# A change to a kernel

A Trainium2 kernel in raw Bass. Each change is traced through the code before it is run; then its result is given, and at the end why.

## The inputs

The reference program's inputs, by name, type and shape:

~~~text
L0_attn_x: float32 [32, 256, 128]
L0_attn_wq: float32 [128, 1024]
L0_attn_wk_down: float32 [128, 64]
L0_attn_wv_down: float32 [128, 64]
L0_attn_wk_up: float32 [32, 128]
L0_attn_wv_up: float32 [32, 128]
L0_attn_wo: float32 [1024, 128]
L0_ffn_g1: float32 [128]
L0_ffn_be1: float32 [128]
L0_ffn_mix_w: float32 [128, 128]
L0_ffn_mix_b: float32 [128]
L0_ffn_g2: float32 [128]
L0_ffn_be2: float32 [128]
L0_ffn_router_w: float32 [128, 8]
L0_ffn_w1: float32 [8, 128, 512]
L0_ffn_b1: float32 [8, 512]
L0_ffn_w2: float32 [8, 512, 128]
L0_ffn_b2: float32 [8, 128]
~~~

## The kernel

This version passes the check below. Parts that the changes do not touch are left out, as marked.

~~~python
from contextlib import ExitStack
import concourse.bass as bass
from concourse import mybir
F32 = mybir.dt.float32
I32 = mybir.dt.int32
U32 = mybir.dt.uint32
F32R = mybir.dt.float32r
BF16 = mybir.dt.bfloat16
ALU = mybir.AluOpType
ACT = mybir.ActivationFunctionType
AX = mybir.AxisListType
P = 128
EPS = 1e-5
MASKED = -1e30
NOWHERE = 1e6
HEADS = 8
GROUPS = 2
REP = HEADS // GROUPS
LAT = 32
EXPERTS = 8
BLOCK = 2 * P
ROW = 132
ACT_HEADS = (0, 2, 4, 6)
PROJECT_SLOTS = (0, 2, 3, 4, 5, 6, 7)
class Item:
    def __init__(self, group, off, count, size=4):
        self.group, self.off, self.count, self.size = group, off, count, size
        self.parity, self.slot = off % 2, off % 4
    def shift(self, d):
        return Item(self.group, self.off + d, self.count, self.size)
    def pair_shift(self, d):
        return Item(self.group, self.off // 2 + d, self.count // 2, self.size // 2)
    def exists(self):
        return not isinstance(self.group, int) or 0 <= self.size * self.group + self.off < self.count
    def n(self, per, k=0):
        return self.group * (self.size * per) + (self.off * per + k) if per else k
    def uses(self, per=16, ring=2):
        return self.group * (self.size // ring * per) + (self.off // ring + 1) * per
def wait(eng, sem, value):
    if not isinstance(value, int) or value > 0:
        eng.wait_ge(sem, value)
def wait_apart(eng, sem, value, apart):
    if not isinstance(value, int) or value > 0:
        eng.wait_ge(sem, value)
        eng.sem_inc(apart)
def in_fours(eng, count, step, before=1, after=1, first=1):
    for i in range(-before, 4 * first):
        step(Item(0, i, count))
    with eng.Fori(first, count // 4 - 1) as j:
        for off in range(4):
            step(Item(j, off, count))
    for i in range(count - 4, count + after):
        step(Item(0, i, count))
def build(nc, x, wq, wk_down, wv_down, wk_up, wv_up, wo, g1, be1, mix_w, mix_b, g2, be2, router_w, w1, b1, w2, b2, out):
    NB, T, D = x.shape
    F = w1.shape[2]
    FT = F // P
    QT = T // P
    assert D == P and QT == 2 and NB % 4 == 0 and FT == 4
    TILES = NB * QT
    SCALE = float(P) ** -0.5
    HB = HEADS
    x_t = x.rearrange("b (t p) d -> b p t d", p=P)
    out_t = out.rearrange("b (t p) d -> b p t d", p=P)
    TOKENS = NB * T
    REGION = TOKENS + BLOCK
    BLOCKS = 2 * TOKENS // BLOCK + EXPERTS
    SPARE = EXPERTS * REGION
    assert BLOCKS % 4 == 0
    queue_d = nc.dram_tensor("queue_scratch", [SPARE + EXPERTS * BLOCK, ROW], F32).ap()
    y_d = nc.dram_tensor("y_scratch", [2 * TOKENS, D], F32).ap()
    y_t = y_d.rearrange("(k b t p) d -> b p k t d", k=2, b=NB, p=P)
    with ExitStack() as ctx:
        stay, attention = ctx.enter_context(ExitStack()), ExitStack()
        def sb(name, shape, dt=F32, part=None):
            return (part or stay).enter_context(nc.sbuf_tensor(name, shape, dt))
        def sem(name):
            return ctx.enter_context(nc.semaphore(name))
        bank = [ctx.enter_context(nc.psum_tensor(f"bank{i}", [P, 512], F32)) for i in range(8)]
        SC, PT, YL, PA, PC = bank[0:2], bank[2], bank[3], bank[4:6], bank[6:8]
# ... lines 81 to 142 left out
        x1T = sb("x1T", [P, T], part=attention)
        x2 = sb("x2", [P, QT, D], part=attention)
        st2 = sb("st2", [P, QT, 6], part=attention)
        mv2 = sb("mv2", [P, QT, 2], part=attention)
        ve2 = sb("ve2", [P, QT], part=attention)
        r2 = sb("r2", [P, QT], part=attention)
        z2_all = sb("z2_all", [P, TILES, D], part=attention)
        z2 = sb("z2", [P, QT, D], part=attention)
        z2T = sb("z2T", [P, T], part=attention)
        logits = sb("logits", [P, 2, QT, EXPERTS], part=attention)
        RT = 2 * QT
        small = [P, RT, EXPERTS]
        shifted = sb("shifted", small, part=attention)
# ... lines 156 to 165 left out
        rank0 = sb("rank0", [P, RT], part=attention)
        rank1 = sb("rank1", [P, RT], part=attention)
        ranks = sb("ranks", [P, 2, RT, EXPERTS], part=attention)
        counts = sb("counts", [P, EXPERTS, RT], part=attention)
        totals = sb("totals", [P, EXPERTS, RT], part=attention)
        keep = sb("keep", [P, EXPERTS, RT], part=attention)
        base = sb("base", [P, EXPERTS], part=attention)
        place = sb("place", small, part=attention)
        picked = sb("picked", small, part=attention)
        slots = sb("slots", [P, 2, RT], U32, part=attention)
        first_expert = sb("first_expert", [P, RT], part=attention)
        stage = sb("stage", [P, RT, ROW], part=attention)
        steps_of = sb("steps_of", [P, TOKENS // BLOCK], part=attention)
        block_no = sb("block_no", [P, BLOCKS], part=attention)
        region = sb("region", [P, EXPERTS], part=attention)
        amount = sb("amount", [P, EXPERTS], part=attention)
        filled = sb("filled", [P, EXPERTS, TOKENS // BLOCK], part=attention)
        n_blocks = sb("n_blocks", [P, EXPERTS], part=attention)
# ... lines 184 to 205 left out
        r3 = sb("r3", [P, 2, QT])
        mr3 = sb("mr3", [P, QT])
        nb3 = sb("nb3", [P, 2, QT])
        o_sb = sb("o_sb", [P, 2, QT, D])
        names = ("w_in0 w_in1 w_in2 w_in3 w_in4 const_ready set_pe set_act set_dve xq_in0 xq_in1 xr_in0 xr_in1 "
                 "s1_pe s1_act s1_dve sc_done max_done exp_done pt_done pt_act pt_dve pv_done "
                 "a_pe a_act a_dve a_pool b_pe b_act b_dve b_pool r_pe r_act r_dve r_pool queued pads_sent "
                 "plan_dve apart_pool apart_pe apart_dve apart_sp xb_in0 xb_in1 xb_in2 xb_in3 t_done zt_done w1_moved up_done silu_done "
                 "down_done y_read dest_done y_sent0 y_sent1 y_sent2 y_sent3 yv_in0 yv_in1 fin_dve fin_pool fin_act o_out0 o_out1").split()
        S = {n: sem(n) for n in names}
        xq_in = [S["xq_in0"], S["xq_in1"]]
        xr_in = [S["xr_in0"], S["xr_in1"]]
        xb_in = [S[f"xb_in{i}"] for i in range(4)]
# ... lines 219 to 223 left out
        s1_pe, s1_act, s1_dve = S["s1_pe"], S["s1_act"], S["s1_dve"]
        sc_done, max_done, exp_done, pt_done, pv_done = (S[n] for n in "sc_done max_done exp_done pt_done pv_done".split())
        pt_act, pt_dve = S["pt_act"], S["pt_dve"]
        a_pe, a_act, a_dve, a_pool = (S[n] for n in "a_pe a_act a_dve a_pool".split())
        b_pe, b_act, b_dve, b_pool = (S[n] for n in "b_pe b_act b_dve b_pool".split())
        r_pe, r_act, r_dve, r_pool = (S[n] for n in "r_pe r_act r_dve r_pool".split())
        queued, pads_sent, plan_dve = S["queued"], S["pads_sent"], S["plan_dve"]
        t_done, zt_done, w1_moved, up_done = (S[n] for n in "t_done zt_done w1_moved up_done".split())
        silu_done, down_done, y_read, dest_done = (S[n] for n in "silu_done down_done y_read dest_done".split())
        fin_dve, fin_pool, fin_act = (S[n] for n in "fin_dve fin_pool fin_act".split())
        NA = len(ACT_HEADS)
        ND = HEADS - NA
        S1 = 7
        A_PE, A_ACT, A_DVE, A_POOL = 3, 2, 7, 9
        B_PE, B_ACT, B_DVE, B_POOL = 3, 2, 9, 4
        R_DVE, R_POOL = 30, 3
        PLAN = 15
        SET_DVE = 17
        CONSTS = 19
        LAG = dict(after=6, first=2)
        def copied(eng, b, h):
            if h in ACT_HEADS:
                wait(eng, pt_act, b.n(NA, sum(k <= h for k in ACT_HEADS)))
            else:
                wait(eng, pt_dve, b.n(ND, sum(k <= h and k not in ACT_HEADS for k in range(HEADS))))
        def lag(b, h, d):
            return b.shift((h - d) // HEADS), (h - d) % HEADS
        block = ctx.enter_context(nc.Block())
        @block.sync
        def _(sp):
# ... lines 254 to 268 left out
            def step(i):
                c, p = i.shift(1), i.shift(1).parity
                if c.exists():
                    wait(sp, s1_pe, c.n(S1, 1 - 2 * S1))
                    sp.dma_start(xq[:, p], x_t[dyn(c)]).then_inc(xq_in[p], 16)
                c, p = i, i.parity
                if c.exists():
                    wait(sp, a_dve, c.n(A_DVE, 3 - 2 * A_DVE))
                    sp.dma_start(xr[:, p], x_t[dyn(c)]).then_inc(xr_in[p], 16)
            def dyn(c):
                return c.n(1)
            sp.wait_ge(const_ready, CONSTS)
            for n in range(EXPERTS):
                sp.dma_start(queue_d[SPARE + n * BLOCK:SPARE + (n + 1) * BLOCK, :].rearrange("(m p) d -> p m d", p=P),
                             pad_rows[:]).then_inc(pads_sent, 16)
            in_fours(sp, NB, step, **LAG)
            sp.wait_ge(plan_dve, 1)
            for e in range(EXPERTS):
                end = sp.value_load(pads_i[0:1, e:e + 1], min_val=0, max_val=SPARE - BLOCK)
                sp.dma_start(queue_d[bass.ds(end, BLOCK), :].rearrange("(m p) d -> p m d", p=P),
                             pad_rows[:]).then_inc(pads_sent, 16)
            sp.wait_ge(pads_sent, 2 * EXPERTS * 16)
            sp.wait_ge(queued, 16 * 2 * TILES)
            sp.wait_ge(plan_dve, PLAN)
            def step(i):
                c, p = i, i.slot
                if c.exists():
                    row = sp.value_load(rows_i[0:1, bass.ds(c.n(1), 1)], min_val=0, max_val=SPARE + (EXPERTS - 1) * BLOCK)
                    wait_apart(sp, t_done, c.n(1, -3), S["apart_sp"])
                    wait_apart(sp, dest_done, c.n(2, -6), S["apart_sp"])
                    sp.dma_start(xb[:, p], queue_d[bass.ds(row, BLOCK), :].rearrange("(m p) d -> p m d", p=P)
                                 ).then_inc(xb_in[p], 16)
# ... lines 301 to 303 left out
            def step(i):
                c, p = i.shift(2), i.shift(2).parity
                if c.exists():
                    wait(sp, fin_dve, c.n(8, 4 - 16))
                    for k in range(2):
                        sp.dma_start(yv[:, p, k], y_t[dyn(c)][:, k]).then_inc(yv_in[p], 16)
                c, p = i.shift(-1), i.shift(-1).parity
                if c.exists():
                    wait(sp, fin_act, c.n(2, 2))
                    sp.dma_start(out_t[dyn(c)], o_sb[:, p]).then_inc(o_out[p], 16)
            in_fours(sp, NB, step, before=2, after=1)
            for p in range(2):
                sp.wait_ge(o_out[p], 16 * NB // 2)
        @block.gpsimd
        def _(pool):
            def const(ins):
                ins.then_inc(const_ready, 1)
            def ramp(t, pattern, start=0, by_row=0):
                const(pool.iota(t, pattern=pattern, base=start, channel_multiplier=by_row,
                                allow_small_or_imprecise_dtypes=True))
# ... lines 324 to 329 left out
            const(pool.memset(pad_rows[:], 0.0))
            const(pool.memset(keep[:], 1.0))
            const(pool.memset(ones8[:], 1.0))
            ramp(region[:], [[REGION, EXPERTS]])
            ramp(steps_of[:], [[BLOCK, TOKENS // BLOCK]])
            ramp(block_no[:], [[1, BLOCKS]])
            const(pool.memset(stage[:], 0.0))
            pool.wait_ge(const_ready, 13)
            const(pool.affine_select(out=ident[:], in_=ident[:], compare_op=ALU.not_equal, fill=1.0,
                                     base=0, pattern=[[-1, P]], channel_multiplier=1))
            const(pool.affine_select(out=mask_bf[:], in_=mask_bf[:], compare_op=ALU.is_ge, fill=MASKED,
                                     base=0, pattern=[[-1, P]], channel_multiplier=1))
            const(pool.affine_select(out=earlier[:], in_=earlier[:], compare_op=ALU.is_ge, fill=0.0,
                                     base=-1, pattern=[[1, P]], channel_multiplier=-1))
            const(pool.memset(pad_rows[:, :, D:D + 1], NOWHERE))
            ramp(stage[:, :, D], [[P, RT]], start=-RT * P, by_row=1)
            pool.wait_ge(const_ready, 18)
            pool.tensor_copy(ident_bf[:], ident[:]).then_inc(const_ready, 1)
            def wait(eng, sem, value):
                wait_apart(eng, sem, value, S["apart_pool"])
            def fetch(q):
                if not q.exists():
                    return
                wait(pool, queued, q.n(16 * 2 * RT))
                wait(pool, r_dve, q.n(R_DVE, R_DVE))
                pool.tensor_copy(stage[:, :, 0:D], z2_all[:, bass.ds(q.n(RT), RT), :]).then_inc(r_pool, 1)
                pool.tensor_scalar(stage[:, :, D], stage[:, :, D], float(RT * P), None, ALU.add,
                                   ALU.bypass).then_inc(r_pool, 1)
                pool.tensor_copy(stage[:, :, D + 1], first_expert[:]).then_inc(r_pool, 1)
                wait(pool, r_pool, q.n(R_POOL, R_POOL))
            def enqueue(q, which):
                if not q.exists():
                    return
                for n in which:
                    k, t = divmod(n, RT)
                    pool.indirect_dma_start(
                        out=queue_d, out_offset=bass.IndirectOffsetOnAxis(ap=slots[:, k, t:t + 1], axis=0),
                        in_=stage[:, t, :], in_offset=None, bounds_check=SPARE - 1, oob_is_err=False,
                    ).then_inc(queued, 16)
            def step(i):
                even = i.parity == 0
                q = i.pair_shift(-3)
                if even:
                    fetch(q)
                c = i.shift(-2)
                if c.exists():
                    wait(pool, b_dve, c.n(B_DVE, 6))
                    pool.tensor_scalar(ve2[:], mv2[:, :, 1], EPS, None, ALU.add, ALU.bypass).then_inc(b_pool, 1)
                    wait(pool, b_pool, c.n(B_POOL, 1))
                    pool.tensor_tensor(r2[:], ve2[:], half_neg[:], ALU.pow).then_inc(b_pool, 1)
                    pool.tensor_tensor(x12[:, bass.ds(c.n(QT), QT), :], x1[:], x2[:], ALU.add).then_inc(b_pool, 1)
                    wait(pool, b_dve, c.n(B_DVE, 8))
                    pool.tensor_copy(z2_all[:, bass.ds(c.n(QT), QT), :], z2[:]).then_inc(b_pool, 1)
                enqueue(q, range(0, 3) if even else range(6, 8))
                c = i.shift(-1)
                if c.exists():
                    wait(pool, a_dve, c.n(A_DVE, 7))
                    pool.tensor_scalar(ve1[:], mv1[:, :, 1], EPS, None, ALU.add, ALU.bypass).then_inc(a_pool, 1)
                    wait(pool, a_pool, c.n(A_POOL, 1))
                    pool.tensor_tensor(r1[:], ve1[:], half_neg[:], ALU.pow).then_inc(a_pool, 1)
                    wait(pool, b_pool, c.n(B_POOL))
                    pool.tensor_tensor(x1[:], a_sb[:], mv1[:, :, 0].unsqueeze(2).broadcast_to([P, QT, D]),
                                       ALU.subtract).then_inc(a_pool, 1)
                    wait(pool, a_pool, c.n(A_POOL, 3))
                    pool.tensor_tensor(x1[:], x1[:], r1[:].unsqueeze(2).broadcast_to([P, QT, D]),
                                       ALU.mult).then_inc(a_pool, 1)
                    wait(pool, a_pool, c.n(A_POOL, 4))
                    pool.tensor_tensor(x1c[:], x1[:], c1[:].unsqueeze(1).broadcast_to([P, QT, D]),
                                       ALU.add).then_inc(a_pool, 1)
                    pool.tensor_tensor(u1[:, 0], mv1[:, :, 1], r1[:], ALU.mult).then_inc(a_pool, 1)
                    wait(pool, a_pool, c.n(A_POOL, 6))
                    pool.tensor_tensor(u1[:, 1], u1[:, 0], r1[:], ALU.mult).then_inc(a_pool, 1)
                    wait(pool, a_pool, c.n(A_POOL, 7))
                    pool.tensor_scalar(u1[:, 2], u1[:, 1], EPS, None, ALU.add, ALU.bypass).then_inc(a_pool, 1)
                    wait(pool, a_pool, c.n(A_POOL, 8))
                    pool.tensor_tensor(rr1[:], u1[:, 2], half_neg[:], ALU.pow).then_inc(a_pool, 1)
                if even:
                    enqueue(q, range(3, 6))
            in_fours(pool, NB, step, **LAG)
            def step(i):
                c, p = i, i.slot
                if c.exists():
                    wait(pool, y_read, c.n(1, 1))
                    wait(pool, dest_done, c.n(2, 2))
                    for m in range(2):
                        pool.indirect_dma_start(
                            out=y_d, out_offset=bass.IndirectOffsetOnAxis(ap=dest[:, p, m:m + 1], axis=0),
                            in_=yb[:, p, m, :], in_offset=None, bounds_check=2 * TOKENS - 1, oob_is_err=False,
                        ).then_inc(y_sent[p], 16)
            in_fours(pool, BLOCKS, step, before=0, after=0)
            def step(i):
                c, p = i, i.parity
                if c.exists():
                    wait(pool, fin_dve, c.n(8, 8))
                    wait(pool, fin_act, c.n(2, -2))
                    pool.tensor_scalar(ve3[:], mv3[:, p, :, 1], EPS, None, ALU.add, ALU.bypass).then_inc(fin_pool, 1)
                    wait(pool, fin_pool, c.n(4, 1))
                    pool.tensor_tensor(r3[:, p], ve3[:], half_neg[:], ALU.pow).then_inc(fin_pool, 1)
                    wait(pool, fin_pool, c.n(4, 2))
                    pool.tensor_tensor(mr3[:], mv3[:, p, :, 0], r3[:, p], ALU.mult).then_inc(fin_pool, 1)
                    wait(pool, fin_pool, c.n(4, 3))
                    pool.tensor_scalar(nb3[:, p], mr3[:], -1.0, None, ALU.mult, ALU.bypass).then_inc(fin_pool, 1)
            in_fours(pool, NB, step, before=0, after=0)
        @block.tensor
        def _(pe):
# ... lines 435 to 481 left out
            def transpose_probs(b, h):
                wait(pe, exp_done, b.n(HB, h + 1))
                copied(pe, *lag(b, h, 1))
                for n in range(3):
                    ins = tr(PT[:, n * P:(n + 1) * P], probs[:, h % 4, n * P:(n + 1) * P], ident[:])
                ins.then_inc(pt_done, 1)
# ... lines 488 to 500 left out
            def s1(c, slot):
                if not c.exists() or slot not in PROJECT_SLOTS:
                    return
                k = PROJECT_SLOTS.index(slot)
                p, pa = c.parity, PA[(c.parity + k) % 2]
                wait(pe, s1_dve, c.n(S1, k - 1))
                if k == 0:
                    wait(pe, xq_in[p], c.uses())
                    for t in range(QT):
                        ins = tr(pa[:, t * P:(t + 1) * P], xq[:, p, t], ident[:])
                elif k == 6:
                    wait_apart(pe, s1_act, c.n(S1, 3), S["apart_pe"])
                    for t in range(QT):
                        for g in range(GROUPS):
                            o = (t * GROUPS + g) * LAT
                            ins = tr(pa[:, o:o + LAT], vT[96:128, g, t * P:(t + 1) * P], ident[96:128, 96:128])
                else:
                    hi, lo = (wkv_hi, wkv_lo) if k == 1 else (wq_hi, wq_lo)
                    rows = 4 * LAT if k == 1 else 3 * LAT
                    wait(pe, s1_dve, c.n(S1, 1))
                    for n in range(2):
                        j = n if k == 1 else 2 * (k - 2) + n
                        o = pa[0:rows, n * T:(n + 1) * T]
                        w_hi, w_lo = (w[:, j].rearrange("p r l -> p (r l)") for w in (hi, lo))
                        mm(o, w_hi, xT_hi[:], start=True, stop=False)
                        mm(o, w_hi, xT_lo[:], start=False, stop=False)
                        ins = mm(o, w_lo, xT_hi[:], start=False, stop=True)
                ins.then_inc(s1_pe, 1)
            def after(b, slot):
                c = b.shift(-1)
                if c.exists() and slot == 1:
                    wait(pe, a_act, c.n(A_ACT, 1))
                    wait(pe, b_act, c.n(B_ACT, 1 - B_ACT))
                    for g in range(GROUPS):
                        for t in range(QT):
                            ins = tr(PC[0][:, (g * QT + t) * P:(g * QT + t + 1) * P],
                                     recb[:, t, g * REP:(g + 1) * REP].rearrange("p h l -> p (h l)"), ident[:])
                    ins.then_inc(a_pe, 1)
                if c.exists() and slot == 4:
                    wait(pe, a_dve, c.n(A_DVE, 2))
                    for t in range(QT):
                        for g in range(GROUPS):
                            ins = mm(PC[0][:, t * P:(t + 1) * P], ylT[:, g, t * P:(t + 1) * P], wvo[:, g, :],
                                     start=g == 0, stop=g == GROUPS - 1)
                    ins.then_inc(a_pe, 1)
                if c.exists() and slot == 7:
                    wait(pe, a_pool, c.n(A_POOL, 4))
                    for t in range(QT):
                        ins = tr(PC[0][:, t * P:(t + 1) * P], x1[:, t], ident[:])
                    ins.then_inc(a_pe, 1)
                c = b.shift(-2)
                if c.exists() and slot == 1:
                    wait(pe, b_dve, c.n(B_DVE))
                    wait(pe, b_act, c.n(B_ACT, 1))
                    for t in range(QT):
                        ins = mm(PC[1][:, t * P:(t + 1) * P], x1T[:, t * P:(t + 1) * P], m1[:], start=True, stop=True)
                    ins.then_inc(b_pe, 1)
                q = b.pair_shift(-2)
                if q.exists() and b.parity == 1 and slot == 3:
                    wait(pe, r_dve, q.n(R_DVE, 17))
                    wait(pe, b_dve, b.shift(-2).n(B_DVE, 2) if b.shift(-2).exists() else 0)
                    hot = both_hot[:].rearrange("p t e -> p (t e)")
                    n = RT * EXPERTS
                    mm(PC[1][:, 0:n], earlier[:], hot, start=True, stop=True)
                    mm(PC[1][:, n:2 * n], ones_bf[:], hot, start=True, stop=True).then_inc(r_pe, 1)
                if c.exists() and slot == 4:
                    wait(pe, b_dve, c.n(B_DVE, 8))
                    q = b.pair_shift(-2)
                    wait(pe, r_dve, (q.n(R_DVE, 18) if b.parity == 1 else q.n(R_DVE, 18 - R_DVE)) if q.exists() or
                         b.parity == 0 else 0)
                    for t in range(QT):
                        ins = tr(PC[1][:, t * P:(t + 1) * P], z2[:, t], ident[:])
                    ins.then_inc(b_pe, 1)
                if c.exists() and slot == 6:
                    wait(pe, b_act, c.n(B_ACT, 2))
                    for t in range(QT):
                        ins = mm(PC[1][:, t * EXPERTS:(t + 1) * EXPERTS], z2T[:, t * P:(t + 1) * P], rg[:],
                                 start=True, stop=True)
                    ins.then_inc(b_pe, 1)
            def step(b):
                for h in range(HEADS):
                    bb, hh = lag(b, h, -1)
                    if bb.exists():
                        scores(bb, hh)
                    bb, hh = lag(b, h, 4)
                    if bb.exists():
                        values(bb, hh)
                    s1(b.shift(1), h)
                    after(b, h)
                    bb, hh = lag(b, h, 2)
                    if bb.exists():
                        transpose_probs(bb, hh)
# ... lines 593 to 595 left out
            def expert_of(eng, c):
                return eng.value_load(experts_i[0:1, bass.ds(c.n(1), 1)], min_val=0, max_val=EXPERTS - 1)
            def rows_to_columns(c):
                p = c.parity
                wait(pe, xb_in[c.slot], c.uses(ring=4))
                wait(pe, zt_done, c.n(1, -1))
                for m in range(2):
                    ins = tr(bank[6 + p][:, m * P:(m + 1) * P], xb[:, c.slot, m, 0:D], ident[:])
                ins.then_inc(t_done, 1)
            def up(c):
                p = c.parity
                wait(pe, zt_done, c.n(1, 1))
                wait(pe, w1_moved, c.n(1, 1))
                for f in range(FT):
                    if f % 2 == 0:
                        wait(pe, silu_done, c.n(FT, f + 2 - 2 * FT))
                    ins = mm(bank[2 * p + f // 2][:, (f % 2) * BLOCK:(f % 2 + 1) * BLOCK], w1_cur[:, p, f * P:(f + 1) * P],
                             zT[:, p], start=True, stop=True)
                    if f % 2:
                        ins.then_inc(up_done, 1)
            def down(c):
                p = c.parity
                e = expert_of(pe, c)
                wait(pe, silu_done, c.n(FT, FT))
                wait(pe, y_read, c.n(1, -1))
                for m in range(2):
                    for f in range(FT):
                        ins = mm(bank[4 + p][:, m * P:(m + 1) * P], hT[:, p, f, m * P:(m + 1) * P],
                                 w2_sb[:, bass.ds(e, 1), f, :].rearrange("p e d -> p (e d)"),
                                 start=f == 0, stop=f == FT - 1)
                ins.then_inc(down_done, 1)
            def step(i):
                if i.shift(1).exists():
                    rows_to_columns(i.shift(1))
                if i.exists():
                    up(i)
                if i.shift(-1).exists():
                    down(i.shift(-1))
            in_fours(pe, BLOCKS, step, before=1, after=1)
        @block.scalar
        def _(act):
# ... lines 637 to 645 left out
            def exps(b, h):
                p, bk = b.parity, SC[h % 2]
                wait(act, max_done, b.n(HB, h + 1))
                wait(act, pt_done, b.n(HB, h - 3))
                for t in range(QT):
                    ins = nc.scalar.activation(probs[:, h % 4, t * P:(t + 1 + t) * P], bk[:, t * T:t * T + (t + 1) * P],
                                               ACT.Exp, bias=negm[:, p, t, h:h + 1], accum_out=sums[:, p, t, h:h + 1])
                ins.then_inc(exp_done, 1)
            def copy_probs(b, h):
                if h in ACT_HEADS:
                    wait(act, pt_done, b.n(HB, h + 1))
                    wait(act, pv_done, b.n(HB, h - 3))
                    cp(probsT[:, h % 4, :], PT[:, 0:3 * P]).then_inc(pt_act, 1)
            def s1(c, slot):
                if not c.exists() or slot not in PROJECT_SLOTS:
                    return
                k = PROJECT_SLOTS.index(slot)
                p, pa = c.parity, PA[(c.parity + k) % 2]
                if k == 6:
                    return
                wait(act, s1_pe, c.n(S1, k + 1))
                if k == 0:
                    cp(xT_hi[:], pa[:, 0:T]).then_inc(s1_act, 1)
                elif k == 1:
                    cp(ks[0:96, p].rearrange("p g t -> p (g t)"), pa[0:96, :]).then_inc(s1_act, 1)
                    cp(vT[96:128].rearrange("p g t -> p (g t)"), pa[96:128, :]).then_inc(s1_act, 1)
                else:
                    j = 2 * (k - 2)
                    cp(qs[0:96, p, j:j + 2].rearrange("p h t -> p (h t)"), pa[0:96, :]).then_inc(s1_act, 1)
            def after(b, slot):
                c = b.shift(-2)
                if c.exists() and slot == 0:
                    wait(act, a_pe, c.n(A_PE, 3))
                    cp(x1T[:], PC[0][:, 0:T]).then_inc(b_act, 1)
                c = b.shift(-1)
                if c.exists() and slot == 0:
                    wait(act, a_dve, c.n(A_DVE, 1))
                    cp(recb[:], recips[:].unsqueeze(3).broadcast_to([P, QT, HEADS, LAT])).then_inc(a_act, 1)
                if c.exists() and slot == 2:
                    wait(act, a_pe, c.n(A_PE, 1))
                    cp(rs_sb[:].rearrange("p g t -> p (g t)"), PC[0][:, :]).then_inc(a_act, 1)
                c = b.shift(-2)
                if c.exists() and slot == 5:
                    wait(act, b_pe, c.n(B_PE, 2))
                    cp(z2T[:], PC[1][:, 0:T]).then_inc(b_act, 1)
                q = b.pair_shift(-2)
                if q.exists() and b.parity == 0 and slot == 2:
                    wait(act, r_dve, q.n(R_DVE, 2))
                    nc.scalar.activation(expd[:], shifted[:], ACT.Exp).then_inc(r_act, 1)
            def step(b):
                for h in range(HEADS):
                    bb, hh = lag(b, h, 3)
                    if bb.exists():
                        copy_probs(bb, hh)
                    bb, hh = lag(b, h, 1)
                    s1(bb.shift(1), hh)
                    if b.exists():
                        exps(b, h)
                    after(b, h)
            in_fours(act, NB, step, **LAG)
            def step(i):
                c, p = i.shift(1), i.shift(1).parity
                if c.exists():
                    wait(act, t_done, c.n(1, 1))
                    wait(act, up_done, c.n(2, -2))
                    cp(zT[:, p], bank[6 + p][:, 0:BLOCK]).then_inc(zt_done, 1)
                c, p = i, i.parity
                if c.exists():
                    for f in range(FT):
                        if f % 2 == 0:
                            wait(act, up_done, c.n(2, f // 2 + 1))
                        if f == 0:
                            wait(act, down_done, c.n(1, -1))
                        nc.scalar.activation(hT[:, p, f, :],
                                             bank[2 * p + f // 2][:, (f % 2) * BLOCK:(f % 2 + 1) * BLOCK],
                                             ACT.Silu, bias=w1_cur[:, p, F + f:F + f + 1]).then_inc(silu_done, 1)
            in_fours(act, BLOCKS, step, before=1, after=0)
            def step(i):
                c, p = i, i.parity
                if c.exists():
                    wait(act, fin_pool, c.n(4, 4))
                    wait(act, o_out[p], c.uses() - 16)
                    for t in range(QT):
                        nc.scalar.activation(o_sb[:, p, t], acc[:, p, t], ACT.Identity, bias=nb3[:, p, t:t + 1],
                                             scale=r3[:, p, t:t + 1]).then_inc(fin_act, 1)
            in_fours(act, NB, step, before=0, after=0)
        @block.vector
        def _(dve):
            v = nc.vector
            links = [0]
            def link(ins):
                links[0] += 1
                ins.then_inc(set_dve, 1)
                dve.wait_ge(set_dve, links[0])
# ... lines 740 to 767 left out
            def maxes(b, h):
                p, bk = b.parity, SC[h % 2]
                wait(dve, sc_done, b.n(HB, h + 1))
                for t in range(QT):
                    ins = v.tensor_reduce(negm[:, p, t, h:h + 1], bk[:, t * T:t * T + (t + 1) * P], axis=AX.X,
                                          op=ALU.max, negate=True)
                ins.then_inc(max_done, 1)
            def copy_probs(b, h):
                if h not in ACT_HEADS:
                    wait(dve, pt_done, b.n(HB, h + 1))
                    wait(dve, pv_done, b.n(HB, h - 3))
                    v.tensor_copy(probsT[:, h % 4, :], PT[:, 0:3 * P]).then_inc(pt_dve, 1)
            def s1(c, slot):
                if not c.exists() or slot not in PROJECT_SLOTS:
                    return
                k = PROJECT_SLOTS.index(slot)
                p, pa = c.parity, PA[(c.parity + k) % 2]
                if k == 0:
                    wait(dve, s1_act, c.n(S1, 1))
                    ins = v.tensor_tensor(xT_lo[:], pa[:, 0:T], xT_hi[:], ALU.subtract)
                elif k == 1:
                    wait(dve, s1_act, c.n(S1, 3))
                    low = ks[64:96, p].rearrange("p g t -> p (g t)")
                    ins = v.tensor_tensor(low, pa[64:96, :], low, ALU.subtract)
                elif k == 6:
                    wait(dve, s1_pe, c.n(S1, 7))
                    ins = v.tensor_copy(v_sb[:, p].rearrange("p t g l -> p (t g l)"), pa[:, 0:QT * GROUPS * LAT])
                else:
                    wait(dve, s1_act, c.n(S1, k + 2))
                    j = 2 * (k - 2)
                    low = qs[32:64, p, j:j + 2].rearrange("p h t -> p (h t)")
                    ins = v.tensor_tensor(low, pa[32:64, :], low, ALU.subtract)
                ins.then_inc(s1_dve, 1)
            def latents(b, slot):
                c = b.shift(-1)
                if c.exists() and slot == 3:
                    wait(dve, a_act, c.n(A_ACT, 2))
                    wait(dve, pv_done, c.n(HB, HEADS))
                    v.tensor_tensor(ylT[:].rearrange("p g t -> p (g t)"), YL[:, :],
                                    rs_sb[:].rearrange("p g t -> p (g t)"), ALU.mult).then_inc(a_dve, 1)
            def stats(src, st, mv, done, value, between=lambda: None):
                between()
                wait(dve, done, value(0))
                for t in range(QT):
                    v.bn_stats(st[:, t], src[:, t]).then_inc(done, 1)
                between()
                wait_apart(dve, done, value(2), S["apart_dve"])
                for t in range(QT):
                    v.bn_aggr(mv[:, t], st[:, t]).then_inc(done, 1)
            def after(b, slot, between):
                c = b.shift(-1)
                if c.exists() and slot == 0:
                    wait(dve, exp_done, c.n(HB, HEADS))
                    v.reciprocal(recips[:], sums[:, c.parity]).then_inc(a_dve, 1)
                if c.exists() and slot == 5:
                    wait(dve, a_pe, c.n(A_PE, 2))
                    wait(dve, xr_in[c.parity], c.uses())
                    v.tensor_tensor(a_sb[:], PC[0][:, 0:T].rearrange("p (t d) -> p t d", t=QT), xr[:, c.parity],
                                    ALU.add).then_inc(a_dve, 1)
                    stats(a_sb, st1, mv1, a_dve, lambda k: c.n(A_DVE, 3 + k), between)
                c = b.shift(-2)
                if c.exists() and slot == 2:
                    wait(dve, b_pe, c.n(B_PE, 1))
                    wait(dve, a_pool, c.n(A_POOL, 9))
                    wait(dve, b_pool, c.n(B_POOL))
                    for t in range(QT):
                        v.scalar_tensor_tensor(x2[:, t], PC[1][:, t * P:(t + 1) * P], rr1[:, t:t + 1], x1c[:, t],
                                               ALU.mult, ALU.add).then_inc(b_dve, 1)
                    stats(x2, st2, mv2, b_dve, lambda k: c.n(B_DVE, 2 + k), between)
                if c.exists() and slot == 3:
                    wait(dve, b_pool, c.n(B_POOL, 2))
                    for t in range(QT):
                        v.tensor_scalar(z2[:, t], x2[:, t], mv2[:, t, 0:1], r2[:, t:t + 1],
                                        ALU.subtract, ALU.mult).then_inc(b_dve, 1)
                if c.exists() and slot == 7:
                    wait(dve, b_pe, c.n(B_PE, 3))
                    v.tensor_tensor(logits[:, c.parity],
                                    PC[1][:, 0:QT * EXPERTS].rearrange("p (t e) -> p t e", t=QT),
                                    rb[:].unsqueeze(1).broadcast_to([P, QT, EXPERTS]), ALU.add).then_inc(b_dve, 1)
            down8 = iota_down[:].unsqueeze(1).broadcast_to(small)
            def over(t):
                return t.unsqueeze(2).broadcast_to(small)
            def by_expert(t):
                return t.rearrange("p t e -> p e t")
            pair_logits = logits[:].rearrange("p b t e -> p (b t) e")
            ROUTE = [
# ... lines 854 to 874 left out
                                               keep[:].rearrange("p e t -> p (e t)"),
                                               counts[:].rearrange("p e t -> p (e t)"), 0.0, ALU.mult, ALU.add),
                lambda q: v.tensor_tensor(place[:], ranks[:, 0], totals[:].rearrange("p e t -> p t e"), ALU.add),
                lambda q: v.tensor_tensor(place[:], place[:], ranks[:, 1], ALU.subtract),
                lambda q: v.tensor_copy(base[:], totals[:, :, RT - 1]),
                lambda q: v.tensor_tensor(picked[:], first_hot[:], place[:], ALU.mult),
                lambda q: v.tensor_reduce(slots[:, 0], picked[:], axis=AX.X, op=ALU.add),
                lambda q: v.tensor_tensor(picked[:], second_hot[:], place[:], ALU.mult),
                lambda q: v.tensor_reduce(slots[:, 1], picked[:], axis=AX.X, op=ALU.add),
                lambda q: v.tensor_scalar(first_expert[:], rank0[:], -1.0, float(EXPERTS), ALU.mult, ALU.add),
                lambda q: v.tensor_copy(weights[:, :, bass.ds(q.n(RT), RT)], top_w[:]),
            ]
            assert len(ROUTE) == R_DVE
            BY_SLOT = (1, 2, 2, 4, 6, 8, 10, 12, 14, 16, 17, 17, 21, 24, 27, 30)
            def route(b, k):
                q = b.pair_shift(-2)
                if not q.exists():
                    return
                wait(dve, r_dve, q.n(R_DVE, k))
                if k == 0:
                    wait(dve, b_dve, b.shift(-4 - b.parity).shift(1).n(B_DVE, B_DVE))
                if k == 2:
                    wait(dve, r_act, q.n(1, 1))
                if k == 17:
                    wait(dve, r_pe, q.n(1, 1))
                if k == 25:
                    wait(dve, queued, q.n(16 * 2 * RT))
                with nc.allow_low_precision(reason="rows of the queues are whole numbers below 2 ** 24"):
                    ROUTE[k](q).then_inc(r_dve, 1)
            def step(b):
                for h in range(HEADS):
                    at = b.parity * HEADS + h
                    left = list(range(BY_SLOT[at - 1] if at else 0, BY_SLOT[at]))
                    def between():
                        if left:
                            route(b, left.pop(0))
                    latents(b, h)
                    bb, hh = lag(b, h, 3)
                    if bb.exists():
                        copy_probs(bb, hh)
                    if len(left) > 3:
                        between()
                    bb, hh = lag(b, h, -1)
                    if bb.exists():
                        maxes(bb, hh)
                    between()
                    bb, hh = lag(b, h, 1)
                    s1(bb.shift(1), hh)
                    between()
                    after(b, h, between)
                    while left:
                        between()
            in_fours(dve, NB, step, **LAG)
            planned = [0]
            def plan(ins):
                planned[0] += 1
                ins.then_inc(plan_dve, 1)
                dve.wait_ge(plan_dve, planned[0])
            dve.wait_ge(r_dve, R_DVE * NB // 2)
            plan(v.tensor_copy(pads_i[:], base[0:1, :]))
            plan(v.scalar_tensor_tensor(amount[:], region[:], -1.0, base[:], ALU.mult, ALU.add))
# ... lines 936 to 954 left out
            def expert_of(c):
                return dve.value_load(experts_i[0:1, bass.ds(c.n(1), 1)], min_val=0, max_val=EXPERTS - 1)
            def step(i):
                c, p = i.shift(1), i.shift(1).parity
                if c.exists():
                    e = expert_of(c)
                    wait(dve, up_done, c.n(2, -2))
                    wait(dve, silu_done, c.n(FT, -FT))
                    v.tensor_copy(w1_cur[:, p], w1_sb[:, bass.ds(e, 1), :].rearrange("p e f -> p (e f)")
                                  ).then_inc(w1_moved, 1)
                c, p = i, i.slot
                if c.exists():
                    wait(dve, xb_in[p], c.uses(ring=4))
                    wait(dve, dest_done, c.n(2))
                    v.tensor_scalar(other[:], xb[:, p, :, D + 1], block_expert[:, bass.ds(c.n(1), 1)], float(TOKENS),
                                    ALU.not_equal, ALU.mult).then_inc(dest_done, 1)
                    wait(dve, dest_done, c.n(2, 1))
                    wait(dve, y_sent[p], c.uses(32, ring=4) - 32)
                    v.tensor_tensor(dest[:, p], other[:], xb[:, p, :, D], ALU.add).then_inc(dest_done, 1)
                c, p = i.shift(-1), i.shift(-1).parity
                if c.exists():
                    e = expert_of(c)
                    wait(dve, down_done, c.n(1, 1))
                    wait(dve, y_sent[c.slot], c.uses(32, ring=4) - 32)
                    v.tensor_tensor(yb[:, c.slot],
                                    bank[4 + p][:, 0:2 * D].rearrange("p (m d) -> p m d", m=2),
                                    b2_bc[:, bass.ds(e, 1), :].broadcast_to([P, 2, D]),
                                    ALU.add).then_inc(y_read, 1)
            in_fours(dve, BLOCKS, step, before=1, after=1)
            def step(i):
                c, p = i, i.parity
                if not c.exists():
                    return
                wait(dve, yv_in[p], c.uses(32))
                wait(dve, fin_act, c.n(2, -2))
                for t in range(QT):
                    tile = bass.ds(c.n(QT, t), 1)
                    v.scalar_tensor_tensor(acc1[:, t], yv[:, p, 0, t], weights[:, 0, tile],
                                           x12[:, tile, :].rearrange("p a d -> p (a d)"),
                                           ALU.mult, ALU.add).then_inc(fin_dve, 1)
                wait(dve, fin_dve, c.n(8, 2))
                for t in range(QT):
                    tile = bass.ds(c.n(QT, t), 1)
                    v.scalar_tensor_tensor(acc[:, p, t], yv[:, p, 1, t], weights[:, 1, tile], acc1[:, t],
                                           ALU.mult, ALU.add).then_inc(fin_dve, 1)
                stats(acc[:, p], st3, mv3[:, p], fin_dve, lambda k: c.n(8, 4 + k))
            in_fours(dve, NB, step, before=0, after=0)
_INS = ['L0_attn_x', 'L0_attn_wq', 'L0_attn_wk_down', 'L0_attn_wv_down', 'L0_attn_wk_up', 'L0_attn_wv_up', 'L0_attn_wo',
        'L0_ffn_g1', 'L0_ffn_be1', 'L0_ffn_mix_w', 'L0_ffn_mix_b', 'L0_ffn_g2', 'L0_ffn_be2', 'L0_ffn_router_w',
        'L0_ffn_w1', 'L0_ffn_b1', 'L0_ffn_w2', 'L0_ffn_b2']
def kernel(**inputs):
# ... lines 1006 to 1010 left out
    for name in _INS:
        a = np.ascontiguousarray(inputs[name])
        arrays[f"in_{name}"] = a
        args.append(nc.dram_tensor(f"in_{name}", a.shape, mybir.dt.from_np(a.dtype), kind="ExternalInput").ap())
    shape = inputs["L0_attn_x"].shape
    args.append(nc.dram_tensor("out_0", shape, F32, kind="ExternalOutput").ap())
# ... lines 1017 to 1020 left out
~~~

## The check

Each version is built for the chip and then run in the instruction-level simulator with its race detector on. The run must end, and the outputs must be finite and agree with the reference within bounds. A version can fail by a data race, a semaphore race, a deadlock, NaN or inf, wrong values, a read of memory that it has not written, or a refusal by the build. The simulator fills memory that was never written with NaN and refuses most reads of bytes that still belong to an earlier tile. The race detector takes semaphore waits and drains, with what follows from them, as order. Queue order serves between TensorE's matmuls and transposes, except in the row-tile case below; on another engine it does not order a compute instruction's write after an earlier compute instruction's read, whatever the distance. It also counts as data races, when nothing orders them, two engines on one PSUM bank and 32-partition quadrant, reads included; two matmuls from different row tiles of one tiling mode into one bank and quadrant; and two Pool instructions in which different Q7 cores both read or both write the same 16 partitions, the cores being counted from each operand's start partition. A wait on an engine's compute instruction covers its earlier compute instructions. Most reads of SBUF or PSUM bytes last written under another tensor's name are refused, padding included.

## Change 1, to the kernel above

~~~diff
--- before.py
+++ after.py
@@ -20,7 +20,7 @@
 EXPERTS = 8
 BLOCK = 2 * P
 ROW = 132
-ACT_HEADS = (0, 2, 4, 6)
+ACT_HEADS = (0, 2, 4, 5, 6)
 PROJECT_SLOTS = (0, 2, 3, 4, 5, 6, 7)
 class Item:
     def __init__(self, group, off, count, size=4):
@@ -146,7 +146,7 @@
         mv2 = sb("mv2", [P, QT, 2], part=attention)
         ve2 = sb("ve2", [P, QT], part=attention)
         r2 = sb("r2", [P, QT], part=attention)
-        z2_all = sb("z2_all", [P, TILES, D], part=attention)
+        rows_all = sb("rows_all", [P, TILES, ROW], part=attention)
         z2 = sb("z2", [P, QT, D], part=attention)
         z2T = sb("z2T", [P, T], part=attention)
         logits = sb("logits", [P, 2, QT, EXPERTS], part=attention)
@@ -172,9 +172,8 @@
         base = sb("base", [P, EXPERTS], part=attention)
         place = sb("place", small, part=attention)
         picked = sb("picked", small, part=attention)
-        slots = sb("slots", [P, 2, RT], U32, part=attention)
-        first_expert = sb("first_expert", [P, RT], part=attention)
-        stage = sb("stage", [P, RT, ROW], part=attention)
+        slots = sb("slots", [P, 2, 2, RT], U32, part=attention)
+        stage = sb("stage", [P, 2, RT, ROW], part=attention)
         steps_of = sb("steps_of", [P, TOKENS // BLOCK], part=attention)
         block_no = sb("block_no", [P, BLOCKS], part=attention)
         region = sb("region", [P, EXPERTS], part=attention)
@@ -209,7 +208,7 @@
         o_sb = sb("o_sb", [P, 2, QT, D])
         names = ("w_in0 w_in1 w_in2 w_in3 w_in4 const_ready set_pe set_act set_dve xq_in0 xq_in1 xr_in0 xr_in1 "
                  "s1_pe s1_act s1_dve sc_done max_done exp_done pt_done pt_act pt_dve pv_done "
-                 "a_pe a_act a_dve a_pool b_pe b_act b_dve b_pool r_pe r_act r_dve r_pool queued pads_sent "
+                 "a_pe a_act a_dve a_pool b_pe b_act b_dve b_pool r_pe r_act r_dve r_pool queued0 queued1 pads_sent "
                  "plan_dve apart_pool apart_pe apart_dve apart_sp xb_in0 xb_in1 xb_in2 xb_in3 t_done zt_done w1_moved up_done silu_done "
                  "down_done y_read dest_done y_sent0 y_sent1 y_sent2 y_sent3 yv_in0 yv_in1 fin_dve fin_pool fin_act o_out0 o_out1").split()
         S = {n: sem(n) for n in names}
@@ -227,7 +226,7 @@
         a_pe, a_act, a_dve, a_pool = (S[n] for n in "a_pe a_act a_dve a_pool".split())
         b_pe, b_act, b_dve, b_pool = (S[n] for n in "b_pe b_act b_dve b_pool".split())
         r_pe, r_act, r_dve, r_pool = (S[n] for n in "r_pe r_act r_dve r_pool".split())
-        queued, pads_sent, plan_dve = S["queued"], S["pads_sent"], S["plan_dve"]
+        queued, pads_sent, plan_dve = [S["queued0"], S["queued1"]], S["pads_sent"], S["plan_dve"]
         t_done, zt_done, w1_moved, up_done = (S[n] for n in "t_done zt_done w1_moved up_done".split())
         silu_done, down_done, y_read, dest_done = (S[n] for n in "silu_done down_done y_read dest_done".split())
         fin_dve, fin_pool, fin_act = (S[n] for n in "fin_dve fin_pool fin_act".split())
@@ -236,7 +235,8 @@
         S1 = 7
         A_PE, A_ACT, A_DVE, A_POOL = 3, 2, 7, 9
         B_PE, B_ACT, B_DVE, B_POOL = 3, 2, 9, 4
-        R_DVE, R_POOL = 30, 3
+        R_DVE = 30
+        QUEUED = 16 * 2 * RT
         PLAN = 15
         SET_DVE = 17
         CONSTS = 19
@@ -288,7 +288,8 @@
                 sp.dma_start(queue_d[bass.ds(end, BLOCK), :].rearrange("(m p) d -> p m d", p=P),
                              pad_rows[:]).then_inc(pads_sent, 16)
             sp.wait_ge(pads_sent, 2 * EXPERTS * 16)
-            sp.wait_ge(queued, 16 * 2 * TILES)
+            for p in range(2):
+                sp.wait_ge(queued[p], QUEUED * NB // 4)
             sp.wait_ge(plan_dve, PLAN)
             def step(i):
                 c, p = i, i.slot
@@ -333,7 +334,7 @@
             ramp(region[:], [[REGION, EXPERTS]])
             ramp(steps_of[:], [[BLOCK, TOKENS // BLOCK]])
             ramp(block_no[:], [[1, BLOCKS]])
-            const(pool.memset(stage[:], 0.0))
+            const(pool.memset(rows_all[:, :, D:], 0.0))
             pool.wait_ge(const_ready, 13)
             const(pool.affine_select(out=ident[:], in_=ident[:], compare_op=ALU.not_equal, fill=1.0,
                                      base=0, pattern=[[-1, P]], channel_multiplier=1))
@@ -342,7 +343,7 @@
             const(pool.affine_select(out=earlier[:], in_=earlier[:], compare_op=ALU.is_ge, fill=0.0,
                                      base=-1, pattern=[[1, P]], channel_multiplier=-1))
             const(pool.memset(pad_rows[:, :, D:D + 1], NOWHERE))
-            ramp(stage[:, :, D], [[P, RT]], start=-RT * P, by_row=1)
+            ramp(rows_all[:, :, D], [[P, TILES]], by_row=1)
             pool.wait_ge(const_ready, 18)
             pool.tensor_copy(ident_bf[:], ident[:]).then_inc(const_ready, 1)
             def wait(eng, sem, value):
@@ -350,22 +351,24 @@
             def fetch(q):
                 if not q.exists():
                     return
-                wait(pool, queued, q.n(16 * 2 * RT))
                 wait(pool, r_dve, q.n(R_DVE, R_DVE))
-                pool.tensor_copy(stage[:, :, 0:D], z2_all[:, bass.ds(q.n(RT), RT), :]).then_inc(r_pool, 1)
-                pool.tensor_scalar(stage[:, :, D], stage[:, :, D], float(RT * P), None, ALU.add,
-                                   ALU.bypass).then_inc(r_pool, 1)
-                pool.tensor_copy(stage[:, :, D + 1], first_expert[:]).then_inc(r_pool, 1)
-                wait(pool, r_pool, q.n(R_POOL, R_POOL))
+                wait(pool, b_pool, q.n(2 * B_POOL, 2 * B_POOL))
+                if isinstance(q.group, int):
+                    pool.sem_inc(r_pool)
+                    return
+                wait(pool, queued[q.parity], q.uses(QUEUED) - QUEUED)
+                pool.tensor_copy(stage[:, q.parity], rows_all[:, bass.ds(q.n(RT), RT), :]).then_inc(r_pool, 1)
+                wait(pool, r_pool, q.n(1, 1))
             def enqueue(q, which):
                 if not q.exists():
                     return
                 for n in which:
                     k, t = divmod(n, RT)
+                    row = rows_all[:, q.n(RT, t), :] if isinstance(q.group, int) else stage[:, q.parity, t, :]
                     pool.indirect_dma_start(
-                        out=queue_d, out_offset=bass.IndirectOffsetOnAxis(ap=slots[:, k, t:t + 1], axis=0),
-                        in_=stage[:, t, :], in_offset=None, bounds_check=SPARE - 1, oob_is_err=False,
-                    ).then_inc(queued, 16)
+                        out=queue_d, out_offset=bass.IndirectOffsetOnAxis(ap=slots[:, q.parity, k, t:t + 1], axis=0),
+                        in_=row, in_offset=None, bounds_check=SPARE - 1, oob_is_err=False,
+                    ).then_inc(queued[q.parity], 16)
             def step(i):
                 even = i.parity == 0
                 q = i.pair_shift(-3)
@@ -379,7 +382,7 @@
                     pool.tensor_tensor(r2[:], ve2[:], half_neg[:], ALU.pow).then_inc(b_pool, 1)
                     pool.tensor_tensor(x12[:, bass.ds(c.n(QT), QT), :], x1[:], x2[:], ALU.add).then_inc(b_pool, 1)
                     wait(pool, b_dve, c.n(B_DVE, 8))
-                    pool.tensor_copy(z2_all[:, bass.ds(c.n(QT), QT), :], z2[:]).then_inc(b_pool, 1)
+                    pool.tensor_copy(rows_all[:, bass.ds(c.n(QT), QT), 0:D], z2[:]).then_inc(b_pool, 1)
                 enqueue(q, range(0, 3) if even else range(6, 8))
                 c = i.shift(-1)
                 if c.exists():
@@ -694,13 +697,13 @@
                     nc.scalar.activation(expd[:], shifted[:], ACT.Exp).then_inc(r_act, 1)
             def step(b):
                 for h in range(HEADS):
-                    bb, hh = lag(b, h, 3)
-                    if bb.exists():
-                        copy_probs(bb, hh)
                     bb, hh = lag(b, h, 1)
                     s1(bb.shift(1), hh)
                     if b.exists():
                         exps(b, h)
+                    bb, hh = lag(b, h, 3)
+                    if bb.exists():
+                        copy_probs(bb, hh)
                     after(b, h)
             in_fours(act, NB, step, **LAG)
             def step(i):
@@ -878,10 +881,10 @@
                 lambda q: v.tensor_tensor(place[:], place[:], ranks[:, 1], ALU.subtract),
                 lambda q: v.tensor_copy(base[:], totals[:, :, RT - 1]),
                 lambda q: v.tensor_tensor(picked[:], first_hot[:], place[:], ALU.mult),
-                lambda q: v.tensor_reduce(slots[:, 0], picked[:], axis=AX.X, op=ALU.add),
+                lambda q: v.tensor_reduce(slots[:, q.parity, 0], picked[:], axis=AX.X, op=ALU.add),
                 lambda q: v.tensor_tensor(picked[:], second_hot[:], place[:], ALU.mult),
-                lambda q: v.tensor_reduce(slots[:, 1], picked[:], axis=AX.X, op=ALU.add),
-                lambda q: v.tensor_scalar(first_expert[:], rank0[:], -1.0, float(EXPERTS), ALU.mult, ALU.add),
+                lambda q: v.tensor_reduce(slots[:, q.parity, 1], picked[:], axis=AX.X, op=ALU.add),
+                lambda q: v.tensor_scalar(rows_all[:, bass.ds(q.n(RT), RT), D + 1], rank0[:], -1.0, float(EXPERTS), ALU.mult, ALU.add),
                 lambda q: v.tensor_copy(weights[:, :, bass.ds(q.n(RT), RT)], top_w[:]),
             ]
             assert len(ROUTE) == R_DVE
@@ -898,7 +901,7 @@
                 if k == 17:
                     wait(dve, r_pe, q.n(1, 1))
                 if k == 25:
-                    wait(dve, queued, q.n(16 * 2 * RT))
+                    wait(dve, queued[q.parity], q.uses(QUEUED) - QUEUED)
                 with nc.allow_low_precision(reason="rows of the queues are whole numbers below 2 ** 24"):
                     ROUTE[k](q).then_inc(r_dve, 1)
             def step(b):
~~~

### Trace

1. The hunks in order.
 - `ACT_HEADS` gains head 5, so NA=5 and ND=3. This touches `pt_act`, `pt_dve`, `probsT` and PT.
 - `z2_all` becomes `rows_all` [P, TILES, 132].
 - `slots` gains a parity dimension, `first_expert` is removed, and `stage` is doubled.
 - `queued` becomes `queued0`/`queued1`.
 - `R_POOL` goes and `QUEUED` comes.
 - The SP waits on both `queued` semaphores.
 - The constants memset and ramp `rows_all`.
 - `fetch` and `enqueue` get static and dynamic forms.
 - Pool copies z2 into `rows_all[..., 0:D]`.
 - On ACT, `copy_probs` moves after `s1` and `exps`.
 - ROUTE 25, 27 and 28 get new outputs, and the k==25 wait is per parity.

2. Counts for head 5. `copied` gives `pt_act` b.n(5, ·) = 1, 2, 3, 4, 5 for heads 0, 2, 4, 5, 6 and `pt_dve` b.n(3, ·) = 1, 2, 3 for heads 1, 3, 7. The ACT test `if h in ACT_HEADS` and the DVE test `if h not in ACT_HEADS` split the heads the same way, one increment each. `NA = len(ACT_HEADS)` and `ND = HEADS - NA` follow. The counts agree.

3. Does head 5 on ACT collide in PT or `probsT`? `transpose_probs` of h waits for `copied(h-1)`, so PT is written only after the other engine's read. ACT's copy of 5 waits `pt_done` ≥ 8b+6, and DVE's copy of 3 finished before transposes of 4 began. Slot 5%4=1 was last written by DVE for head 1. ACT waits `pv_done` ≥ 8b+2, so PE has used head 1, provided `values` waits for its copy (lines left out, `copied` is defined for it). There is no bank conflict.

4. Can the new ACT order close a cycle? ACT step h is now s1(h-1), exps(h), copy(h-3).
 - exps(h) waits `max_done` of h, which DVE issues in its step h-1, after copy(h-4).
 - That DVE copy needs PE's transpose of h-4 (PE step h-2), which needs copied(h-5), done at ACT step h-2.
 - exps(h) also waits `pt_done` ≥ h-3, meaning head h-4, which is the same transpose.
 - scores(h) is in PE step h-1. Before it stands PE step h-2 with transpose h-4. In PE step h-1, values(h-5) needs ACT step h-2.
 - PE step h transposes h-2 and needs copied(h-3), from ACT step h after exps(h). exps(h) needs nothing from PE step h.
 - ACT s1(h-1) needs PE step h-1's s1, which needs an earlier DVE s1, DVE step h-2 at the latest. That needs sc_done(h-1) from PE step h-2 and the ACT s1 from step h-2 at the latest.
Every edge points to an earlier place. The scores wait is left out; with two SC banks it can ask for exps(h-2), also earlier. No cycle.

5. Did `copy_probs` ahead of `exps` and `s1` order anything else? `probs` slot reuse has its own `wait(act, pt_done, b.n(HB, h - 3))`. The `qs`, `ks`, `xT_hi` and `vT` writes wait `s1_pe`, and a wait on a PE instruction covers PE's earlier reads. On DVE, losing head 5's wait leaves `z2` guarded by `b_pe`/`b_pool`, `ylT` by `pv_done` and `a_sb` by `a_pool` 9. Closed by those lines.

6. Constants. One memset replaces one memset and one ramp replaces one ramp, so 13, 18 and 19 stand. Columns D..D+3 of every tile are zeroed before `pool.wait_ge(const_ready, 13)`. Then column D gets t·128+p. Formerly pair 0 had -512+512+t·128+p, so the token numbers are equal. D+2 and D+3 stay zero, so no unwritten byte reaches the stage or the DMA.

7. The parity arithmetic. For the first loop trip g=2, off=0, `pair_shift(-3)` gives off -3, size 2, pair 2·2-3=1, parity -3%2=1. `uses(128)` = 2·128+(-2+1)·128 = 128, minus 128 is 0, right for the first odd pair. With off=2, pair 2 has parity 0 and uses = 256+0, minus 128 = 128, which is pair 0's eight DMAs. With g=3, off=0, pair 3 gives 384-128-128=128, which is pair 1. In DVE's k==25, pair j=2g-2 gives g·128-128, all earlier same-parity pairs.

8. `r_pool`. Static pair 0 (i=6) does `sem_inc`, value 1. Dynamic pair 1 copies, then waits q.n(1,1) = 4-3+1 = 2. Could another increment meet that wait? Only Pool increments it, and nothing further is issued before the wait. The epilogue increments with no wait. Consistent.

9. The static path drops the `queued` wait. Does it mix DMA increments of pairs q-2 and q in one semaphore? The DMAs of q follow `wait(pool, r_dve, q.n(R_DVE, R_DVE))`, and step 30 of DVE follows its k==25 wait for all of q-2. So q-2 has landed before q is issued. The same wait orders the overwrite of `slots[:, q.parity]` after the DMAs that read those offsets. It is not a cycle either: pair q routes at b=2q+4, 2q+5, and q-2 is enqueued at i=2q+2, 2q+3.

10. Who writes the row a static DMA reads? Columns 0:D come from Pool with `b_pool` 4 of both batches, and the wait is 8(q+1). Column D+1 comes from DVE route 28, covered by `r_dve` 30. Columns D, D+2 and D+3 are from step 6. No tile of `rows_all` is rewritten by a later pair, and DVE's column of pair q and Pool's z2 of batch 2q+2 or 2q+3 are in different tiles. The dynamic copy into `stage[:, q.parity]` waits for the DMAs that read it and is itself waited for.

11. The SP total: NB/2 pairs, NB/4 per parity, 8 DMAs of 16 each, so 128·NB/4 each. That equals `QUEUED * NB//4`. Two pairs in flight write different queue rows, as eight DMAs of one pair already do.

12. `attention` memory is presumably reused by the expert phase (lines left out). DMAs now read `rows_all` until the last pair lands. `xb` is loaded after SP's `queued` waits, and `zT`, `hT`, `dest` and `yb` follow from it. `w1_cur` does not: DVE writes it at i=-1 with no wait on `queued`. Does it lie over `rows_all`? The start of `rows_all` is unmoved. In the passing code Pool's last `fetch` read `z2_all` with no order against that DVE write on any printed line, and hidden lines cannot use `queued` or `R_POOL` without breaking now. An overlap there would already have been a race. The added 16·TILES bytes at the tail are new, and for `w1_cur` to fall there, the expert tensors before it would have to outsize most of the attention part. Unproved from print, but unlikely.

13. Legality. The Pool operands are SBUF and start at partition 0, so each core keeps its own 16 partitions. The route outputs are [P, RT], with `slots` U32 under the low-precision permission. The DMA source is one contiguous 528-byte run per partition. `RT` is defined before `QUEUED`. The space growth is 16·TILES + 2112 + 32 - 16 bytes, and the total cannot be formed.

14. Weighing. No printed line yields a race, a cycle or a wrong count. The riskiest new access is the static DMA straight from `rows_all`, closed by the `r_dve` and `b_pool` waits in `fetch`. The remaining doubt is the hidden overlay of `w1_cur` and the space total. The forecast is a pass.

Verdict before the run: it passes the check (chance of passing: 84 in 100).

### Result

The version passed the check.

## Why change 1 passed

A near version failed with a semaphore race:

~~~text
SemaphoreRace: DVE (I-8836) waits for semaphore $135 queued >= 128, which can be met by Pool (I-908) (incremented it to 16), Pool (I-911) (incremented it to 32), Pool (I-914) (incremented it to 48), Pool (I-942) (incremented it to 64), Pool (I-945) (incremented it to 80), Pool (I-948) (incremented it to 96), Pool (I-961) (incremented it to 112), Pool (I-964) (incremented it to 128) and also by Pool (I-1064) (incremented it to 144), Pool (I-1067) (incremented it to 160), Pool (I-1070) (incremented it to 176), Pool (I-1114) (incremented it to 192), Pool (I-1117) (incremented it to 208), Pool (I-1120) (incremented it to 224), Pool (I-1149) (incremented it to 240), Pool (I-1152) (incremented it  [cut]
~~~

From that version to this one (the hunks that bear on the fault; one other is left out):

~~~diff
--- before.py
+++ after.py
@@ -209,5 +209,5 @@
         names = ("w_in0 w_in1 w_in2 w_in3 w_in4 const_ready set_pe set_act set_dve xq_in0 xq_in1 xr_in0 xr_in1 "
                  "s1_pe s1_act s1_dve sc_done max_done exp_done pt_done pt_act pt_dve pv_done "
-                 "a_pe a_act a_dve a_pool b_pe b_act b_dve b_pool r_pe r_act r_dve r_pool queued pads_sent "
+                 "a_pe a_act a_dve a_pool b_pe b_act b_dve b_pool r_pe r_act r_dve r_pool queued0 queued1 pads_sent "
                  "plan_dve apart_pool apart_pe apart_dve apart_sp xb_in0 xb_in1 xb_in2 xb_in3 t_done zt_done w1_moved up_done silu_done "
                  "down_done y_read dest_done y_sent0 y_sent1 y_sent2 y_sent3 yv_in0 yv_in1 fin_dve fin_pool fin_act o_out0 o_out1").split()
@@ -227,5 +227,5 @@
         b_pe, b_act, b_dve, b_pool = (S[n] for n in "b_pe b_act b_dve b_pool".split())
         r_pe, r_act, r_dve, r_pool = (S[n] for n in "r_pe r_act r_dve r_pool".split())
-        queued, pads_sent, plan_dve = S["queued"], S["pads_sent"], S["plan_dve"]
+        queued, pads_sent, plan_dve = [S["queued0"], S["queued1"]], S["pads_sent"], S["plan_dve"]
         t_done, zt_done, w1_moved, up_done = (S[n] for n in "t_done zt_done w1_moved up_done".split())
         silu_done, down_done, y_read, dest_done = (S[n] for n in "silu_done down_done y_read dest_done".split())
@@ -237,4 +237,5 @@
         B_PE, B_ACT, B_DVE, B_POOL = 3, 2, 9, 4
         R_DVE = 30
+        QUEUED = 16 * 2 * RT
         PLAN = 15
         SET_DVE = 17
@@ -288,5 +289,6 @@
                              pad_rows[:]).then_inc(pads_sent, 16)
             sp.wait_ge(pads_sent, 2 * EXPERTS * 16)
-            sp.wait_ge(queued, 16 * 2 * TILES)
+            for p in range(2):
+                sp.wait_ge(queued[p], QUEUED * NB // 4)
             sp.wait_ge(plan_dve, PLAN)
             def step(i):
@@ -355,5 +357,5 @@
                     pool.sem_inc(r_pool)
                     return
-                wait(pool, queued, q.n(16 * 2 * RT, -16 * 2 * RT))
+                wait(pool, queued[q.parity], q.uses(QUEUED) - QUEUED)
                 pool.tensor_copy(stage[:, q.parity], rows_all[:, bass.ds(q.n(RT), RT), :]).then_inc(r_pool, 1)
                 wait(pool, r_pool, q.n(1, 1))
@@ -367,5 +369,5 @@
                         out=queue_d, out_offset=bass.IndirectOffsetOnAxis(ap=slots[:, q.parity, k, t:t + 1], axis=0),
                         in_=row, in_offset=None, bounds_check=SPARE - 1, oob_is_err=False,
-                    ).then_inc(queued, 16)
+                    ).then_inc(queued[q.parity], 16)
             def step(i):
                 even = i.parity == 0
@@ -900,5 +902,5 @@
                     wait(dve, r_pe, q.n(1, 1))
                 if k == 25:
-                    wait(dve, queued, q.n(16 * 2 * RT, -16 * 2 * RT))
+                    wait(dve, queued[q.parity], q.uses(QUEUED) - QUEUED)
                 with nc.allow_low_precision(reason="rows of the queues are whole numbers below 2 ** 24"):
                     ROUTE[k](q).then_inc(r_dve, 1)
~~~

The riskiest point is DVE's wait at `k == 25`, just before ROUTE 25 and 27 overwrite `slots[:, q.parity]`. Pair q is routed at b = 2q+4 and 2q+5, and pair q-1 is enqueued at i = 2q+4 and 2q+5, so q-1's scatters may be in flight while DVE asks whether q-2's have landed.

In the near version both pairs incremented one `queued`. For pair 2, `q.n(16 * 2 * RT, -16 * 2 * RT)` is 256-128 = 128. The message lists eight Pool increments reaching 128 (likely pair 0) and then others from 144 up (likely pair 1) that can also meet the wait.

The deciding rule is in the message: a wait must not be one that an increment it did not count can also meet, unless that increment is ordered after the wait or after the increments that the wait counted. The Trainium skill's DMA page gives the same hazard on trn2: with two DMAs in flight on one semaphore, the later one's early engine completions can fill the count before the earlier one has landed.

Here `.then_inc(queued[q.parity], 16)` sends pair 1 to `queued1`. The wait `q.uses(QUEUED) - QUEUED` on `queued0` is still 128 for pair 2, and only pair 0 can supply it. The next same-parity pair is issued only after `wait(pool, r_dve, q.n(R_DVE, R_DVE))`, which follows DVE's wait.

The trace in hindsight. The forecast was right. Step 9 decided it: it asked whether increments of q-2 and q mix on one semaphore and closed that with the `r_dve` wait behind DVE's `k == 25` wait. Step 7 gave the per-parity counts (0, 128, 128), and step 11 the final total of 128·NB/4 for each semaphore. The trace did not spell out that pair q-1 is the one a shared `queued` would let in. Step 12 rested on left-out lines and a guess about the overlay of `w1_cur`, step 13 could not form the space total, and step 3 assumed a wait in `values`, which is not printed. The pass settles these doubts for the build and the simulator only.

To carry over. When a wait on a DMA semaphore is relaxed so that the previous group may still be in flight, check that the groups in flight together increment different semaphores, and that the increments of the next group on the same semaphore are ordered after the wait for the earlier one or after the earlier one's increments.
